# A change to a kernel

A Trainium2 kernel in raw Bass. Each change is traced through the code before it is run; then its result is given, and at the end why.

## The inputs

The reference program's inputs, by name, type and shape:

~~~text
x: float32 [8, 128, 256]
ctx_2048: float32 [8, 128, 256]
mask_SxS2_bc0: bool [128, 128]
mask_BxS2_bk0: bool [8, 128]
g_xattn: float32 [1]
g_ffn: float32 [1]
L0_xattn_Wq: float32 [256, 256]
L0_xattn_bq: float32 [256]
L0_xattn_Wk: float32 [64, 256]
L0_xattn_bk: float32 [64]
L0_xattn_Wv: float32 [64, 256]
L0_xattn_bv: float32 [64]
L0_xattn_Wo: float32 [256, 256]
L0_xattn_bo: float32 [256]
L0_ffn_router_w: float32 [256, 16]
L0_ffn_gate_w: float32 [16, 256, 96]
L0_ffn_up_w: float32 [16, 256, 96]
L0_ffn_down_w: float32 [16, 96, 256]
~~~

## The kernel

This version passes the check below. Parts that the changes do not touch are left out, as marked.

~~~python
import numpy as np
from contextlib import ExitStack
import concourse.bass as bass
from concourse import mybir
P = 128
NB = 8
L = 128
NT = NB * L
D = 256
DC = D // P
HD = 8
G = 8
R = 4
GH = G // 2
QR = GH * HD
NQ = 2
TH = NT // NQ
TPH = NB // NQ
E = 16
F = 96
EPS = 1e-5
BIG = float(2 ** 100)
SCALE = 1.0 / float(np.sqrt(np.float32(HD)))
VW = 32
KR = 3 * QR + 2 * G
KZ = 3
LEAD = 12
CH = NB * G
FT = E * F // P
UL = 3
WR = 3
GUC = 2 * DC * P
C_ID, C_G, C_IOTA, C_EPS, C_MH, C_E, C_N = 0, 128, 144, 160, 168, 176, 180
F32 = mybir.dt.float32
F32R = mybir.dt.float32r
BF16 = mybir.dt.bfloat16
U8 = mybir.dt.uint8
U32 = mybir.dt.uint32
ALU = mybir.AluOpType
ACT = mybir.ActivationFunctionType
X = mybir.AxisListType.X
# ... lines 42 to 54 left out
def expert_rows():
    e = np.arange(2 * E)[:, None] % E
    return (np.arange(FT * P)[None, :] // F == e).astype(np.bool_)
def build(nc, x, ctx_in, m_qk, m_pad, g_x, g_f, Wq, bq, Wk, bk, Wv, bv, Wo, bo, Rw, Gw, Uw, Dw, consts, pick, out):
    es = ExitStack()
    with es:
        def sb(name, shape, dt=F32):
            return es.enter_context(nc.sbuf_tensor(name, shape, dt))
        def sem(name):
            return es.enter_context(nc.semaphore(name))
        cst = sb("cst", [P, C_N])
        ident = cst[:, C_ID:C_ID + P]
        ident_b = sb("ident_b", [P, P], BF16)
        x_sb = sb("x_sb", [P, NB, D])
        xb_sb = sb("xb_sb", [P, NB, D])
# ... lines 70 to 74 left out
        NQW, NKW = DC * D, DC * P
        w_t = sb("w_t", [P, FT * P + NT], F32R)
        wq = [w_t[:, i * NQW:(i + 1) * NQW].rearrange("p (c n) -> p c n", c=DC) for i in range(2)]
        wkv = [w_t[:, 2 * NQW + i * NKW:2 * NQW + (i + 1) * NKW].rearrange("p (c n) -> p c n", c=DC) for i in range(2)]
        wo = [sb(f"wo{i}", [P, DC, D], F32R) for i in range(2)]
# ... lines 80 to 83 left out
        NBC = 2 * R + 3
        bperm = sb("bperm", [NBC, P])
        bias = sb("bias", [P, 16])
        q4 = sb("q4", [P, 2, R, NT], F32R)
        k4 = sb("k4", [P, 2, NT], F32R)
        kz = sb("kz", [P, KZ, G, L], F32R)
        vT = sb("vT", [P, NT])
        vz = sb("vz", [P, NB, G, VW])
        mqk_u = sb("mqk_u", [P, L], U8)
        pad_u = sb("pad_u", [P, NB * L], U8)
        mqk = sb("mqk", [P, L])
        padf = sb("padf", [P, NB * L])
        cmask = sb("cmask", [P, NB, L], BF16)
        bo_b = sb("bo_b", [P, D])
        gate = sb("gate", [P, 2])
        tg = sb("tg", [P, 2])
        stats = sb("stats", [P, NB, 6])
        mv = sb("mv", [P, NB, 2])
        vare = sb("vare", [P, NB])
        rstd = sb("rstd", [P, NB])
        mneg = sb("mneg", [P, R, G])
        mt = sb("mt", [P, R, KR], F32R)
        pT = sb("pT", [P, 2, G // 2, R * L])
        o_sb = sb("o_sb", [P, 2, R * L])
        rden = sb("rden", [P, 2, R, G // 2])
# ... lines 109 to 135 left out
        zero = sb("zero", [P, 1])
        def gu_view(t, flat):
            return t[:].rearrange(flat)[:, 0:WR * GUC].rearrange("p (s m c f) -> p s m c f", s=WR, m=2, c=DC)
        raw_gu = gu_view(c_sb, "p b d -> p (b d)")
        w_gu = [gu_view(t, "p c n -> p (c n)") for t in cT]
        raw_d = padf[:, 0:WR * D].rearrange("p (s n) -> p s n", s=WR)
        w_d = [sb(f"w_d{i}", [P, WR, D], F32R) for i in range(2)]
        bank = [es.enter_context(nc.psum_tensor(f"bank{i}", [P, 512], F32)) for i in range(8)]
# ... lines 144 to 152 left out
        xb_ok = sem("xb_ok")
        kz_ok = sem("kz_ok")
# ... lines 155 to 158 left out
        brow_ok = sem("brow_ok")
        d_q4 = [[sem(f"d_q4_{h}_{r}") for r in range(R)] for h in range(NQ)]
        job_done = sem("job_done")
        job_hi = sem("job_hi")
        job_lo = sem("job_lo")
        q_lo = sem("q_lo")
        k_ok = sem("k_ok")
        v_ok = sem("v_ok")
        mt_ok = sem("mt_ok")
        s_done = sem("s_done")
        max_ok = sem("max_ok")
        m_parts = sem("m_parts")
        st_done = sem("st_done")
        p_done = sem("p_done")
        pv_done = sem("pv_done")
        o_ok = sem("o_ok")
        masks_f = sem("masks_f")
        rw_ok = sem("rw_ok")
        vec = sem("vec")
        tg_ok = sem("tg_ok")
        dif_ok, e2_ok, c2_ok = sem("dif_ok"), sem("e2_ok"), sem("c2_ok")
        w_ok = sem("w_ok")
        wd_ok = sem("wd_ok")
        g_done = sem("g_done")
        u_done = sem("u_done")
        u_free = sem("u_free")
        a_ok = sem("a_ok")
        h_ok = sem("h_ok")
        y_done = sem("y_done")
        fin_ok = sem("fin_ok")
        PHASE_A = [("wkv",), ("c", 0, 0), ("c", 0, 1), ("wq",), ("x", 0, 0), ("x", 0, 1), ("bias",), ("kv", 0),
                   ("q", 0, 0), ("q", 0, 1), ("c", 1, 0), ("c", 1, 1), ("MT", 0)]
        AT_SLOT = {("vn", 0): 0, ("wo",): 8, ("x", 1, 0): 5, ("x", 1, 1): 6,
                   ("kv", 1): 3, ("q", 1, 0): 8, ("q", 1, 1): 11, ("vn", 1): 16}
        NORM_SLOT = {}
        for b in range(NB):
            if b:
                AT_SLOT["MT", b] = G * b - 3
            at = {0: (7, 10, 13, 15, 18, 19), NB - 1: (7, 9, 10, 12, 14, 15)}.get(b, (7, 10, 12, 14, 18, 19))
            for j, k in zip((("TO", b, 0), ("TO", b, 1), ("AT", b), ("WO", b), None, ("YT", b)), at):
                if j:
                    AT_SLOT[j] = G * b + k
                else:
                    NORM_SLOT[b] = G * b + k
        ROUTE = {"SC": (48, 73), "SN": (49, 75), "best": (51, 76), "weights": (53, 77), "CT": (55, 78)}
# ... lines 204 to 206 left out
        ORDER = [(t, h) for h in range(NQ) for t in range(WR)] + [(t, h) for t in range(WR, FT) for h in range(NQ)]
        LASTN = {t: max(n for n, (u, _) in enumerate(ORDER) if u == t) for t in range(FT)}
        UP_SLOT = {0: 64, 1: 66, 2: 70, 3: 74, 4: 76, 5: 78}
        CB_SLOT = {0: 65, 1: 69, 2: 71, 3: 79}
        DOWN_SLOT = {0: 68, 1: 71, 2: 76}
        SLOTS = 82
        for n, s in CB_SLOT.items():
            AT_SLOT["CB", n] = s
        LATER = sorted(AT_SLOT, key=lambda j: AT_SLOT[j])
        LATER += [("CB", n) for n in range(len(CB_SLOT), len(ORDER))]
        JOBS = PHASE_A + LATER
        NA = len(PHASE_A)
        jn = {j: n for n, j in enumerate(JOBS)}
        ALL = (0, 1, 2, 3)
# ... lines 221 to 225 left out
        ln = {j: n for n, j in enumerate(j for j in JOBS if j[0] not in ("MT", "q", "kv"))}
        def emptied(j):
            if j[0] == "MT":
                return mt_ok, j[1] + 1
            if j[0] == "q":
                return q_lo, R * j[1] + 2 * (j[2] + 1)
            if j[0] == "kv":
                return k_ok, 2 * (j[1] + 1)
            return job_lo, ln[j] + 1
        BANK = {j: 2 + n % 6 if n < NA else 6 + n % 2 for n, j in enumerate(JOBS)}
        def jbank(j):
            return bank[BANK[j]]
        def before(j):
            same = [k for k in JOBS[:jn[j]] if BANK[k] == BANK[j]]
            return same[-1] if same else None
        def issued(s):
            return min(CH, LEAD + s + 1)
        def ahead(s):
            return range(issued(s - 1), issued(s))
        def jobs_at(s):
            return [j for j in LATER if AT_SLOT.get(j) == s]
        def takes_at(s):
            return ([(j, (2, 3)) for j in jobs_at(s - 2) if j[0] == "q"] +
                    [(j, (0, 1) if j[0] == "q" else ALL) for j in jobs_at(s - 1)])
        def toks(t):
            return slice(t * L, (t + 1) * L)
        def half(h):
            return slice(h * TH, (h + 1) * TH)
        def pieces(t):
            out_, at = [], P * t
            while at < P * (t + 1):
                e = at // F
                n = min((e + 1) * F, P * (t + 1)) - at
                out_.append((e, at - e * F, at - e * F + n, at - P * t))
                at += n
            return out_
        block = es.enter_context(nc.Block())
        @block.sync
        def _(sp):
            sp.dma_start(x_sb[:, 0:2, :], x[0:2].rearrange("b p d -> p b d")).then_inc(d_x0, 16)
            sp.dma_start(x_sb[:, 2:TPH, :], x[2:TPH].rearrange("b p d -> p b d")).then_inc(d_x, 16)
            sp.dma_start(c_sb[:, 0:TPH, :], ctx_in[0:TPH].rearrange("b p d -> p b d")).then_inc(d_ctx, 16)
            sp.dma_start(wq_n[:], Wq.rearrange("(o p) d -> p o d", p=P)).then_inc(d_wq, 16)
            for hf in range(2):
                sp.dma_start(bperm[hf * R:(hf + 1) * R, 0:QR].rearrange("r (g d) -> r g d", g=GH),
                             bq.rearrange("(h g r d) -> h r g d", h=2, g=GH, r=R)[hf]).then_inc(d_b, 16)
            sp.dma_start(bperm[2 * R:2 * R + 2, 0:QR], bk.rearrange("(h n) -> h n", h=2)).then_inc(d_b, 16)
            sp.dma_start(bperm[NBC - 1:NBC, :].rearrange("a (u n) -> a u n", u=2),
                         bv.rearrange("(a n) -> a n", a=1).unsqueeze(1).to_broadcast([1, 2, 64])).then_inc(d_b, 16)
            sp.dma_start(gate[:, 0:1], g_x.rearrange("(a n) -> a n", a=1).to_broadcast([P, 1])).then_inc(d_gate, 16)
            sp.dma_start(gate[:, 1:2], g_f.rearrange("(a n) -> a n", a=1).to_broadcast([P, 1])).then_inc(d_gate, 16)
            sp.dma_start(bo_b[:], bo.rearrange("(a n) -> a n", a=1).to_broadcast([P, D])).then_inc(d_bo, 16)
            sp.dma_start(pad_u[:], m_pad.rearrange("(a b) k -> a (b k)", a=1).to_broadcast([P, NB * L])).then_inc(d_mask, 16)
            sp.dma_start(mqk_u[:], m_qk).then_inc(d_mask, 16)
            def copy_queries(h):
                for r in range(R):
                    sp.wait_ge(job_hi, hn["q", h, r // 2] + 2 * (r % 2 + 1))
                    sp.dma_start(q4[2 * QR:3 * QR, :, r, half(h)].bitcast(F32),
                                 q4[0:QR, :, r, half(h)].bitcast(F32)).then_inc(d_q4[h][r], 16)
            sp.wait_ge(d_x, 16)
            sp.dma_start(x_sb[:, TPH:NB, :], x[TPH:NB].rearrange("b p d -> p b d")).then_inc(d_x, 16)
            sp.wait_ge(d_ctx, 16)
            sp.dma_start(c_sb[:, TPH:NB, :], ctx_in[TPH:NB].rearrange("b p d -> p b d")).then_inc(d_ctx, 16)
            sp.dma_start(wo_n[:], Wo.rearrange("(o p) d -> p o d", p=P)).then_inc(d_wo, 16)
            sp.dma_start(rw_n[:], Rw.rearrange("(c p) e -> p c e", p=P)).then_inc(d_rw, 16)
            sp.dma_start(pick_n[:], pick).then_inc(d_pick, 16)
            copy_queries(0)
            sp.wait_ge(job_done, jn["c", 1, 1] + 1)
            sp.wait_ge(mask_ok, 1)
            for t in range(FT):
                if t >= WR:
                    sp.wait_ge(wd_ok, t - WR + 1)
                s = t % WR
                for m, W in enumerate((Gw, Uw)):
                    for e, f0, f1, at in pieces(t):
                        sp.dma_start(raw_gu[:, s, m, :, at:at + f1 - f0],
                                     W[e, :, f0:f1].rearrange("(c p) f -> p c f", p=P)).then_inc(d_raw[s], 16)
                sp.dma_start(raw_d[:, s], Dw.rearrange("e f d -> (e f) d")[t * P:(t + 1) * P]).then_inc(d_raw[s], 16)
                if t == WR - 1:
                    copy_queries(1)
            for y in range(NB // 2):
                sp.wait_ge(fin_ok, y + 1)
                sp.dma_start(out[2 * y:2 * y + 2].rearrange("b p d -> p b d"), x_sb[:, 2 * y:2 * y + 2]).then_inc(d_out, 16)
            sp.wait_ge(d_out, 16 * (NB // 2))
        raw_count = []
        for t in range(FT):
            raw_count.append(16 * (2 * len(pieces(t)) + 1) + (raw_count[t - WR] if t >= WR else 0))
        @block.gpsimd
        def _(pool):
            n_own = [0]
            def step(ins):
                n_own[0] += 1
                ins.then_inc(pool_step, 1)
                pool.wait_ge(pool_step, n_own[0])
            def inverse_deviation(k, t0, n):
                pool.wait_ge(var_ok, k + 1)
                step(pool.tensor_tensor(vare[:, t0:t0 + n], mv[:, t0:t0 + n, 1], cst[:, C_EPS:C_EPS + n], ALU.add))
                pool.tensor_tensor(rstd[:, t0:t0 + n], vare[:, t0:t0 + n], cst[:, C_MH:C_MH + n],
                                   ALU.pow).then_inc(rstd_ok, 1)
            pool.memset(k4[:].bitcast(F32), 1.0)
            pool.memset(zero[:], 0.0).then_inc(pool_init, 1)
            pool.memset(vz[:], 0.0).then_inc(pool_init, 1)
            pool.wait_ge(d_cst, 16)
            inverse_deviation(0, 0, TPH)
            pool.wait_ge(pool_init, 2)
            pool.memset(vz[:, :, :, HD:HD + 1], 1.0)
            pool.memset(mt[:].bitcast(F32), 0.0)
            pool.tensor_copy(ident_b[:], ident).then_inc(pool_init, 1)
            def separate_keys(b):
                if b >= KZ:
                    pool.wait_ge(st_done, G * (b - KZ + 1))
                s = b % KZ
                for hf in range(2):
                    if b == 0:
                        pool.wait_ge(k_ok, hf + 1)
                    g = slice(GH * hf, GH * (hf + 1))
                    ins = pool.tensor_tensor(
                        kz[0:KR, s, g],
                        k4[0:KR, hf, toks(b)].bitcast(F32).unsqueeze(1).to_broadcast([KR, GH, L]),
                        cst[0:KR, C_G + GH * hf:C_G + GH * (hf + 1)].unsqueeze(2).to_broadcast([KR, GH, L]), ALU.mult)
                    ins.then_inc(kz_ok, 1)
            pool.wait_ge(masks_f, 2)
            pool.tensor_tensor(cmask[:], padf[:].rearrange("p (b k) -> p b k", b=NB),
                               mqk[:].unsqueeze(1).to_broadcast([P, NB, L]), ALU.add).then_inc(mask_ok, 1)
            separate_keys(0)
            separate_keys(1)
            separate_keys(2)
            inverse_deviation(1, TPH, TPH)
            pool.wait_ge(tg_ok, 1)
            pool.wait_ge(d_bo, 16)
            step(pool.tensor_tensor(bo_b[:], bo_b[:], tg[:, 0:1].to_broadcast([P, D]), ALU.mult))
            pool.wait_ge(d_x, 32)
            pool.tensor_tensor(xb_sb[:], x_sb[:], bo_b[:].unsqueeze(1).to_broadcast([P, NB, D]), ALU.add).then_inc(xb_ok, 1)
            def split_weights(t):
                s = t % WR
                pool.wait_ge(d_raw[s], raw_count[t])
                if t == 0:
                    pool.wait_ge(job_done, jn["kv", 1] + 1)
                gu = raw_gu[:, s]
                if t >= WR:
                    pool.wait_ge(u_done, LASTN[t - WR] + 1)
                step(pool.tensor_tensor(w_gu[0][:, s], gu, zero[:].unsqueeze(2).unsqueeze(3).to_broadcast([P, 2, DC, P]), ALU.add))
                pool.tensor_tensor(w_gu[1][:, s], gu, w_gu[0][:, s].bitcast(F32), ALU.subtract).then_inc(w_ok, 1)
                if t >= WR:
                    pool.wait_ge(y_done, 2 * (LASTN[t - WR] + 1))
                step(pool.tensor_tensor(w_d[0][:, s], raw_d[:, s], zero[:].to_broadcast([P, D]), ALU.add))
                pool.tensor_tensor(w_d[1][:, s], raw_d[:, s], w_d[0][:, s].bitcast(F32), ALU.subtract).then_inc(wd_ok, 1)
            for b in range(NB):
                if b + KZ < NB:
                    if b + KZ == TPH:
                        pool.wait_ge(*emptied(("kv", 1)))
                    separate_keys(b + KZ)
                if b == 1:
                    pool.memset(rw[0][:].bitcast(F32), 0.0)
                    pool.memset(rw[1][:].bitcast(F32), 0.0).then_inc(pool_init, 1)
                    pool.wait_ge(job_done, jn["q", 1, 1] + 1)
                    step(pool.memset(w_t[:, 0:FT * P + NT].bitcast(F32), 0.0))
                    pool.wait_ge(d_pick, 16)
                    pool.tensor_copy(pick_r[0:2 * E], pick_n[:]).then_inc(pick_ok, 1)
                if b in (3, 4, 5):
                    split_weights(b - 3)
                inverse_deviation(NQ + b, b, 1)
                if b in (TPH, NB - 1):
                    h = b // (NB - 1)
                    t4 = slice(h * TPH, (h + 1) * TPH)
                    pool.wait_ge(dif_ok, h + 1)
                    pool.tensor_tensor(e2[:, t4], cst[:, C_E:C_E + TPH], dif[:, t4], ALU.pow).then_inc(e2_ok, 1)
            for t in range(WR, FT):
                split_weights(t)
        @block.scalar
        def _(sc):
            sc.dma_start(cst[:], consts).then_inc(d_cst, 16)
            sc.dma_start(wkv_n[0:64, :], Wk).then_inc(d_wkv, 16)
            sc.dma_start(wkv_n[64:128, :], Wv).then_inc(d_wkv, 16)
            def high(j, parts=ALL):
                sc.wait_ge(job_done, jn[j] + 1)
                ps, k = jbank(j), j[0]
                if k == "wkv":
                    ins = nc.scalar.copy(wkv[0], ps[:, 0:NKW].rearrange("p (c n) -> p c n", c=DC))
                elif k == "wq":
                    for c in range(DC):
                        ins = nc.scalar.copy(wq[0][:, c].rearrange("p (r g d) -> p r g d", r=R, g=G),
                                             ps[:, c * D:(c + 1) * D].rearrange("p (g r d) -> p r g d", g=G, r=R))
                elif k == "wo":
# ... lines 410 to 427 left out
                elif k == "MT":
                    rows = slice(3 * QR, KR)
                    src = ps[rows, :].rearrange("p (r q) -> p r q", r=R)
                    nc.scalar.copy(q4[rows, 0, :, toks(j[1])], src)
                    nc.scalar.copy(q4[rows, 1, :, toks(j[1])], src).then_inc(mt_ok, 1)
                    return
                elif k == "AT":
# ... lines 435 to 440 left out
            def take_values(h):
                nc.scalar.activation(vT[64:128, half(h)], jbank(("kv", h))[64:128, :], ACT.Identity,
                                     bias=bias[64:128, NBC - 1:NBC]).then_inc(v_ok, 1)
            for j in PHASE_A:
                if j == ("kv", 0):
                    sc.wait_ge(d_gate, 32)
                    nc.scalar.activation(tg[:], gate[:], ACT.Tanh).then_inc(tg_ok, 1)
                    sc.wait_ge(*emptied(("bias",)))
                if j in hn:
                    high(j)
# ... lines 451 to 453 left out
            def copy_o(b, hf):
                sc.wait_ge(pv_done, 2 * b + hf + 1)
                if b:
                    sc.wait_ge(job_done, jn["TO", b - 1, hf] + 1)
                nc.scalar.copy(o_sb[:, hf], bank[4 + hf][:]).then_inc(o_ok, 1)
            def silu(n):
                sc.wait_ge(g_done, n + 1)
                if n >= 2:
                    sc.wait_ge(u_free, n - 1)
                nc.scalar.activation(act_g[:, n % 2], bank[0][:], ACT.Silu).then_inc(a_ok, 1)
            for s in range(SLOTS):
# ... lines 465 to 469 left out
                if s < CH:
                    b, i = s // G, s % G
                    sc.wait_ge(st_done, s + 1)
                    if b and i % 4 == 0:
                        sc.wait_ge(pv_done, 2 * (b - 1) + i // 4 + 1)
                    nc.scalar.activation(pT[:, i // 4, i % 4, :], bank[2 + s % 2][:], ACT.Exp,
                                         scale=SCALE).then_inc(p_done, 1)
                if s % G == 6 and s < CH:
                    copy_o(s // G, 0)
# ... lines 479 to 486 left out
        def _(ve):
            n_own = [0]
            def own(ins):
                n_own[0] += 1
                return ins.then_inc(vec, 1)
            def settle():
                ve.wait_ge(vec, n_own[0])
            def statistics(t0, n):
                for t in range(t0, t0 + n):
                    own(nc.vector.bn_stats(stats[:, t], x_sb[:, t]))
                settle()
                for t in range(t0, t0 + n):
                    ins = nc.vector.bn_aggr(mv[:, t], stats[:, t])
                ins.then_inc(var_ok, 1)
            def normalise(k, t0, n):
                ve.wait_ge(rstd_ok, k + 1)
                for t in range(t0, t0 + n):
                    ins = nc.vector.tensor_scalar(xn[:, t], x_sb[:, t], mv[:, t, 0:1], rstd[:, t:t + 1],
                                                  ALU.subtract, ALU.mult)
                ins.then_inc(xn_ok, 1)
            def minus(dst, ps, hi):
                return nc.vector.tensor_tensor(dst, ps, hi.bitcast(F32), ALU.subtract)
            def minus_biased(dst, ps, col, hi):
                return nc.vector.scalar_tensor_tensor(dst, ps, col, hi.bitcast(F32), ALU.add, ALU.subtract)
            def take(j, parts=ALL):
                ps, k = jbank(j), j[0]
                ve.wait_ge(job_done, jn[j] + 1)
                if j in hn and k not in ("q", "kv"):
                    ve.wait_ge(job_hi, hn[j] + 1)
                if k == "bias":
                    ins = nc.vector.tensor_copy(bias[:, 0:NBC], ps[:, 0:NBC])
                elif k == "wkv":
                    ins = minus(wkv[1], ps[:, 0:NKW].rearrange("p (c n) -> p c n", c=DC), wkv[0])
                elif k == "wq":
                    for c in range(DC):
                        ins = minus(wq[1][:, c].rearrange("p (r g d) -> p r g d", r=R, g=G),
                                    ps[:, c * D:(c + 1) * D].rearrange("p (g r d) -> p r g d", g=G, r=R),
                                    wq[0][:, c].rearrange("p (r g d) -> p r g d", r=R, g=G))
                elif k == "wo":
                    ins = minus(wo[1][:], ps[:].rearrange("p (c n) -> p c n", c=DC), wo[0][:])
                elif k in ("c", "x"):
                    t = cT if k == "c" else xT
                    ins = minus(t[1][:, j[2], half(j[1])], ps[:], t[0][:, j[2], half(j[1])])
                elif k == "kv":
                    s = half(j[1])
                    for hf in range(2):
                        ve.wait_ge(job_hi, hn[j] + hf + 1)
                        nc.vector.tensor_copy(k4[QR:2 * QR, hf, s], k4[0:QR, hf, s].bitcast(F32))
                        minus_biased(k4[2 * QR:3 * QR, hf, s], ps[QR * hf:QR * (hf + 1), :],
                                     bias[0:QR, 2 * R + hf:2 * R + hf + 1], k4[0:QR, hf, s]).then_inc(k_ok, 1)
                    return
                elif k == "vn":
# ... lines 539 to 550 left out
                elif k == "TO":
                    _, b, hf = j
                    v = ps[:].rearrange("p (r j c) -> p r j c", r=R, c=VW)
                    if b:
                        ve.wait_ge(*emptied(("TO", b - 1, hf)))
                        ve.wait_ge(job_done, jn["AT", b - 1] + 1)
                    own(nc.vector.reciprocal(rden[:, hf], v[:, :, :, HD]))
                    settle()
                    a = an[:, 4 * hf:4 * hf + 4].rearrange("p j r d -> p r j d")
                    ins = nc.vector.tensor_tensor(a, v[:, :, :, 0:HD], rden[:, hf].unsqueeze(3).to_broadcast([P, R, 4, HD]),
                                                  ALU.mult)
                elif k == "AT":
                    ins = minus(aT[1][:], ps[:, 0:D].rearrange("p (c q) -> p c q", c=DC), aT[0][:])
                elif k == "WO":
                    b = j[1]
                    if b == 0:
                        ve.wait_ge(xb_ok, 1)
                    ins = nc.vector.scalar_tensor_tensor(x_sb[:, b], ps[:, 0:D], tg[:, 0:1], xb_sb[:, b], ALU.mult, ALU.add)
                elif k == "YT":
                    s = toks(j[1])
                    ins = minus(xT[1][:, :, s], ps[:, 0:D].rearrange("p (c q) -> p c q", c=DC), xT[0][:, :, s])
                elif k == "SC":
                    ins = nc.vector.tensor_copy(s16[0:E, half(j[1])], ps[0:E, :])
                elif k == "SN":
                    t = slice(j[1] * TPH, (j[1] + 1) * TPH)
                    ins = nc.vector.tensor_copy(sn[:, t], ps[:, 0:TPH * E].rearrange("p (b e) -> p b e", b=TPH))
                elif k == "CT":
                    ins = nc.vector.tensor_copy(cwT[0:2 * E, half(j[1])], ps[0:2 * E, :])
                ins.then_inc(job_lo, 1)
                if k == "WO":
                    ve.wait_ge(*emptied(j))
                    statistics(j[1], 1)
            ve.wait_ge(d_x0, 16)
# ... lines 584 to 590 left out
            ins.then_inc(var_ok, 1)
            take(("wkv",))
            normalise(0, 0, TPH)
            take(("c", 0, 0))
            take(("c", 0, 1))
            take(("wq",))
            ve.wait_ge(d_b, 64)
            nc.vector.tensor_copy(bperm[0:2 * R + 2, QR:P].rearrange("p (u n) -> p u n", n=QR),
                                  bperm[0:2 * R + 2, 0:QR].unsqueeze(1).to_broadcast([2 * R + 2, P // QR - 1, QR])).then_inc(brow_ok, 1)
            take(("x", 0, 0))
            take(("x", 0, 1))
            ve.wait_ge(d_mask, 32)
            nc.vector.tensor_scalar(mqk[:], mqk_u[:], -BIG, None, ALU.mult).then_inc(masks_f, 1)
            nc.vector.tensor_scalar(padf[:], pad_u[:], -BIG, None, ALU.mult).then_inc(masks_f, 1)
            take(("bias",))
            take(("kv", 0))
            take(("q", 0, 0))
            def row_max(n):
                r, hf = n % G // 2, n % 2
                ve.wait_ge(s_done, n + 1)
                if n >= G:
                    ve.wait_ge(m_parts, n // G)
                nc.vector.tensor_reduce(mneg[:, r, 4 * hf:4 * hf + 4], bank[n % 2][:].rearrange("p (g k) -> p g k", g=4),
                                        X, ALU.max, negate=True).then_inc(max_ok, 1)
            def max_parts(b):
                ve.wait_ge(max_ok, G * (b + 1))
                if b:
                    ve.wait_ge(job_done, jn["MT", b - 1] + 1)
                else:
                    ve.wait_ge(pool_init, 3)
                own(nc.vector.tensor_copy(mt[:, :, 3 * QR:3 * QR + G], mneg[:]))
                settle()
                nc.vector.tensor_tensor(mt[:, :, 3 * QR + G:KR], mneg[:], mt[:, :, 3 * QR:3 * QR + G].bitcast(F32), ALU.subtract).then_inc(m_parts, 1)
            def best_two(h):
                ve.wait_ge(*emptied(("SN", h)))
                tiles = range(h * TPH, (h + 1) * TPH)
                t4 = slice(h * TPH, (h + 1) * TPH)
                for t in tiles:
                    own(nc.vector.max(top[:, t], sn[:, t]))
                settle()
                nc.vector.tensor_tensor(dif[:, t4], top[:, t4, 1], top[:, t4, 0], ALU.subtract).then_inc(dif_ok, 1)
                for t in tiles:
                    own(nc.vector.max_index(topi[:, t], top[:, t], sn[:, t]))
# ... lines 634 to 640 left out
            def expert_weights(h):
# ... lines 642 to 656 left out
                settle()
                nc.vector.tensor_tensor(c2[:, t4, 1], comb[:, t4], c2[:, t4, 0].bitcast(F32), ALU.subtract).then_inc(c2_ok, 1)
            def gated(n):
                ve.wait_ge(a_ok, n + 1)
                ve.wait_ge(u_done, n + 1)
                if n == 0:
                    ve.wait_ge(pv_done, 2 * NB)
                if n >= UL:
                    ve.wait_ge(job_lo, ln["CB", n - UL] + 1)
                nc.vector.tensor_tensor(h_su[:, n % UL], act_g[:, n % 2], bank[1][:], ALU.mult).then_inc(u_free, 1)
            def weigh(n):
                j = ("CB", n)
                ve.wait_ge(u_free, n + 1)
                ve.wait_ge(job_done, jn[j] + 1)
                if n:
                    ve.wait_ge(h_ok, n)
                nc.vector.tensor_tensor(h_all, h_su[:, n % UL], jbank(j)[:], ALU.mult).then_inc(job_lo, 1)
                ve.wait_ge(*emptied(j))
                if n >= 2:
                    ve.wait_ge(y_done, 2 * (n - 1))
                own(nc.vector.tensor_copy(hh[:, n % 2], h_all))
                settle()
                nc.vector.tensor_tensor(hl[:, n % 2], h_all, hh[:, n % 2].bitcast(F32), ALU.subtract).then_inc(h_ok, 1)
            take(("q", 0, 1), (0, 1))
            for n in range(G):
# ... lines 682 to 690 left out
            for s in range(SLOTS):
                if s == 0:
                    statistics(TPH, TPH)
                if s == 20:
# ... lines 695 to 697 left out
                    settle()
                    nc.vector.tensor_tensor(rw[1][:, :, 0:E], rw_n[:], rw[0][:, :, 0:E].bitcast(F32), ALU.subtract).then_inc(rw_ok, 1)
                for j, parts in takes_at(s):
                    if j[0] == "CB":
# ... lines 702 to 726 left out
            for y in range(NB // 2):
                ve.wait_ge(y_done, 2 * (len(ORDER) - NQ + y // 2) + y % 2 + 1)
                for t in (2 * y, 2 * y + 1):
                    ins = nc.vector.tensor_tensor(x_sb[:, t], bank[2 + y][:, t % 2 * D:(t % 2 + 1) * D], x_sb[:, t], ALU.add)
                ins.then_inc(fin_ok, 1)
        @block.tensor
        def _(pe):
            def mm(dst, a, b, start, stop):
                return nc.tensor.matmul(dst, a, b, start=start, stop=stop, skip_group_check=True)
            def three(dst, st, mv_, chunks, first=True):
                terms = [(st[0], mv_[0]), (st[0], mv_[1]), (st[1], mv_[0])]
                last = None
                for c in range(chunks):
                    for k, (a, b) in enumerate(terms):
                        last = mm(dst, a(c), b(c), first and c == 0 and k == 0, c == chunks - 1 and k == 2)
                return last
            def job(j):
                if before(j) is not None:
                    pe.wait_ge(*emptied(before(j)))
                    if before(j)[0] == "kv":
                        pe.wait_ge(v_ok, before(j)[1] + 1)
                ps, k = jbank(j), j[0]
                if k == "bias":
                    pe.wait_ge(brow_ok, 1)
                    pe.wait_ge(d_cst, 16)
                    ins = nc.tensor.transpose(ps[:, 0:NBC], bperm[:], ident[0:NBC, 0:NBC])
                elif k == "wkv":
                    pe.wait_ge(d_wkv, 32)
                    for c in range(DC):
                        ins = nc.tensor.transpose(ps[:, c * P:(c + 1) * P], wkv_n[:, c * P:(c + 1) * P], ident)
                elif k in ("wq", "wo"):
                    src = wq_n if k == "wq" else wo_n
                    pe.wait_ge(d_wq if k == "wq" else d_wo, 16)
                    for c in range(DC):
                        for o in range(DC):
                            ins = nc.tensor.transpose(ps[:, c * D + o * P:c * D + (o + 1) * P],
                                                      src[:, o, c * P:(c + 1) * P], ident)
                elif k in ("c", "x"):
                    _, h, c = j
# ... lines 766 to 777 left out
                elif k == "kv":
                    pe.wait_ge(*emptied(("c", j[1], 1)))
                    ins = three(ps[:], [lambda c, i=i: wkv[i][:, c] for i in range(2)],
                                [lambda c, i=i: cT[i][:, c, half(j[1])] for i in range(2)], DC)
                elif k == "q":
                    pe.wait_ge(*emptied(("x", j[1], 1)))
                    ins = three(ps[:], [lambda c, i=i: wq[i][:, c, j[2] * P:(j[2] + 1) * P] for i in range(2)],
                                [lambda c, i=i: xT[i][:, c, half(j[1])] for i in range(2)], DC)
# ... lines 786 to 793 left out
                elif k == "AT":
                    pe.wait_ge(*emptied(("TO", j[1], 1)))
                    a = an[:].rearrange("p g r d -> p (g r d)")
                    for c in range(DC):
                        ins = nc.tensor.transpose(ps[:, c * L:(c + 1) * L], a[:, c * P:(c + 1) * P], ident)
                elif k == "WO":
                    pe.wait_ge(*emptied(("AT", j[1])))
                    ins = three(ps[:, 0:D], [lambda c, i=i: aT[i][:, c] for i in range(2)],
                                [lambda c, i=i: wo[i][:, c] for i in range(2)], DC)
                elif k == "YT":
                    pe.wait_ge(xn_ok, NQ + j[1] + 1)
                    for c in range(DC):
                        ins = nc.tensor.transpose(ps[:, c * L:(c + 1) * L], xn[:, j[1], c * P:(c + 1) * P], ident)
                elif k == "SC":
                    pe.wait_ge(*emptied(("YT", (j[1] + 1) * TPH - 1)))
                    pe.wait_ge(rw_ok, 1)
                    ins = three(ps[:], [lambda c, i=i: rw[i][:, c] for i in range(2)],
                                [lambda c, i=i: xT[i][:, c, half(j[1])] for i in range(2)], DC)
                elif k == "SN":
                    pe.wait_ge(*emptied(("SC", j[1])))
                    for t in range(TPH):
                        ins = nc.tensor.transpose(ps[:, t * E:(t + 1) * E], s16[0:E, toks(j[1] * TPH + t)], ident[0:E, 0:E])
# ... lines 816 to 820 left out
                elif k == "CB":
                    t, h = ORDER[j[1]]
                    pe.wait_ge(*emptied(("CT", h)))
                    pe.wait_ge(pick_ok, 1)
                    ins = mm(ps[:], pick_r[:, t * P:(t + 1) * P], cwT[:, half(h)], True, True)
# ... lines 826 to 828 left out
            def scores_q(n):
                b, r, hf = n // G, n % G // 2, n % 2
                if n >= 2:
                    pe.wait_ge(max_ok, n - 1)
                if n % G < 2:
                    pe.wait_ge(kz_ok, 2 * b + hf + 1)
                if b % TPH == 0 and hf == 0:
                    pe.wait_ge(q_lo, R * (b // TPH) + r + 1)
                    pe.wait_ge(d_q4[b // TPH][r], 16)
                s, g4, ps = b % KZ, slice(4 * hf, 4 * hf + 4), bank[n % 2]
                mm(ps[:], q4[0:3 * QR, hf, r, toks(b)], kz[0:3 * QR, s, g4].rearrange("p g k -> p (g k)"), True, False)
                mm(ps[:], ident_b[:], cmask[:, b].unsqueeze(1).to_broadcast([P, 4, L]), False, True).then_inc(s_done, 1)
            def scores_k(n):
                b, g = n // G, n % G
                if n >= 2:
                    pe.wait_ge(p_done, n - 1)
                if g == 0:
                    pe.wait_ge(*emptied(("MT", b)))
                s, ps = b % KZ, bank[2 + n % 2][:].rearrange("p (r q) -> p r q", r=R)
                mm(ps, cmask[:, b], ident_b[:].unsqueeze(1).to_broadcast([P, R, L]), True, False)
                mm(ps, kz[0:KR, s, g], q4[0:KR, g // GH, :, toks(b)], False, True).then_inc(st_done, 1)
            def weigh_values(b, hf):
                pe.wait_ge(p_done, G * b + 4 * hf + 4)
                if b:
                    pe.wait_ge(o_ok, 2 * (b - 1) + hf + 1)
                for j in range(4):
                    ins = mm(bank[4 + hf][VW * j:VW * (j + 1), :], vz[:, b, 4 * hf + j], pT[:, hf, j], True, True)
                ins.then_inc(pv_done, 1)
            def up(n):
                t, h = ORDER[n]
                s = t % WR
                pe.wait_ge(w_ok, t + 1)
                pe.wait_ge(*emptied(("YT", (h + 1) * TPH - 1)))
                if n == 0:
                    pe.wait_ge(max_ok, CH)
                for m, done, free in ((0, g_done, a_ok), (1, u_done, u_free)):
                    if n:
                        pe.wait_ge(free, n)
                    three(bank[m][:], [lambda c, i=i: w_gu[i][:, s, m, c] for i in range(2)],
                          [lambda c, i=i: xT[i][:, c, half(h)] for i in range(2)], DC).then_inc(done, 1)
            def down(n):
# ... lines 870 to 873 left out
                if n == 0:
                    pe.wait_ge(p_done, CH)
                    pe.wait_ge(o_ok, 2 * NB)
                for u in range(TPH):
# ... lines 878 to 910 left out
_INS = ['x', 'ctx_2048', 'mask_SxS2_bc0', 'mask_BxS2_bk0', 'g_xattn', 'g_ffn', 'L0_xattn_Wq', 'L0_xattn_bq',
        'L0_xattn_Wk', 'L0_xattn_bk', 'L0_xattn_Wv', 'L0_xattn_bv', 'L0_xattn_Wo', 'L0_xattn_bo',
        'L0_ffn_router_w', 'L0_ffn_gate_w', 'L0_ffn_up_w', 'L0_ffn_down_w']
def kernel(**inputs):
# ... lines 915 to 918 left out
    for name in _INS:
        a = np.ascontiguousarray(inputs[name])
        arrays[f"in_{name}"] = a
        args.append(nc.dram_tensor(f"in_{name}", a.shape, mybir.dt.from_np(a.dtype), kind="ExternalInput").ap())
    c = shape_constants()
    arrays["shape_constants"] = c
    args.append(nc.dram_tensor("shape_constants", c.shape, F32, kind="ExternalInput").ap())
    c = expert_rows()
    arrays["expert_rows"] = c
    args.append(nc.dram_tensor("expert_rows", c.shape, U8, kind="ExternalInput").ap())
    args.append(nc.dram_tensor("out_0", (NB, L, D), F32, kind="ExternalOutput").ap())
# ... lines 930 to 933 left out
~~~

## The check

Each version is built for the chip and then run in the instruction-level simulator with its race detector on. The run must end, and the outputs must be finite and agree with the reference within bounds. A version can fail by a data race, a semaphore race, a deadlock, NaN or inf, wrong values, a read of memory that it has not written, or a refusal by the build. The simulator fills memory that was never written with NaN and refuses most reads of bytes that still belong to an earlier tile. The race detector takes semaphore waits and drains, with what follows from them, as order. Queue order serves between TensorE's matmuls and transposes, except in the row-tile case below; on another engine it does not order a compute instruction's write after an earlier compute instruction's read, whatever the distance. It also counts as data races, when nothing orders them, two engines on one PSUM bank and 32-partition quadrant, reads included; two matmuls from different row tiles of one tiling mode into one bank and quadrant; and two Pool instructions in which different Q7 cores both read or both write the same 16 partitions, the cores being counted from each operand's start partition. A wait on an engine's compute instruction covers its earlier compute instructions. Most reads of SBUF or PSUM bytes last written under another tensor's name are refused, padding included.

## Change 1, to the kernel above

~~~diff
--- before.py
+++ after.py
@@ -25,6 +25,7 @@
 KR = 3 * QR + 2 * G
 KZ = 3
 LEAD = 12
+CLIPPED = (0, 2, 4, 6)
 CH = NB * G
 FT = E * F // P
 UL = 3
@@ -94,6 +95,11 @@
         mqk = sb("mqk", [P, L])
         padf = sb("padf", [P, NB * L])
         cmask = sb("cmask", [P, NB, L], BF16)
+        pad8_u = sb("pad8_u", [NB, L], U8)
+        pad8 = sb("pad8", [NB, L])
+        cap_q = sb("cap_q", [P, L])
+        cap_p = sb("cap_p", [P, NB])
+        cap = sb("cap", [P, NB, L])
         bo_b = sb("bo_b", [P, D])
         gate = sb("gate", [P, 2])
         tg = sb("tg", [P, 2])
@@ -170,6 +176,9 @@
         m_parts = sem("m_parts")
         st_done = sem("st_done")
         p_done = sem("p_done")
+        clip_ok = sem("clip_ok")
+        cap_ok = sem("cap_ok")
+        d_pad8 = sem("d_pad8")
         pv_done = sem("pv_done")
         o_ok = sem("o_ok")
         masks_f = sem("masks_f")
@@ -186,8 +195,11 @@
         h_ok = sem("h_ok")
         y_done = sem("y_done")
         fin_ok = sem("fin_ok")
-        PHASE_A = [("wkv",), ("c", 0, 0), ("c", 0, 1), ("wq",), ("x", 0, 0), ("x", 0, 1), ("bias",), ("kv", 0),
+        PHASE_A = [("wkv",), ("c", 0, 0), ("c", 0, 1), ("wq",), ("x", 0, 0), ("x", 0, 1), ("bias",), ("mask",), ("kv", 0),
                    ("q", 0, 0), ("q", 0, 1), ("c", 1, 0), ("c", 1, 1), ("MT", 0)]
+        CLIPS = [n for n in range(CH) if n % G in CLIPPED]
+        def clips_before(n):
+            return sum(m < n for m in CLIPS)
         AT_SLOT = {("vn", 0): 0, ("wo",): 8, ("x", 1, 0): 5, ("x", 1, 1): 6,
                    ("kv", 1): 3, ("q", 1, 0): 8, ("q", 1, 1): 11, ("vn", 1): 16}
         NORM_SLOT = {}
@@ -277,6 +289,7 @@
             sp.dma_start(bo_b[:], bo.rearrange("(a n) -> a n", a=1).to_broadcast([P, D])).then_inc(d_bo, 16)
             sp.dma_start(pad_u[:], m_pad.rearrange("(a b) k -> a (b k)", a=1).to_broadcast([P, NB * L])).then_inc(d_mask, 16)
             sp.dma_start(mqk_u[:], m_qk).then_inc(d_mask, 16)
+            sp.dma_start(pad8_u[:], m_pad).then_inc(d_pad8, 16)
             def copy_queries(h):
                 for r in range(R):
                     sp.wait_ge(job_hi, hn["q", h, r // 2] + 2 * (r % 2 + 1))
@@ -331,67 +344,92 @@
             pool.memset(vz[:, :, :, HD:HD + 1], 1.0)
             pool.memset(mt[:].bitcast(F32), 0.0)
             pool.tensor_copy(ident_b[:], ident).then_inc(pool_init, 1)
-            def separate_keys(b):
+            def separate_keys(b, hf):
                 if b >= KZ:
                     pool.wait_ge(st_done, G * (b - KZ + 1))
+                if b == TPH:
+                    pool.wait_ge(*emptied(("kv", 1)))
                 s = b % KZ
-                for hf in range(2):
-                    if b == 0:
-                        pool.wait_ge(k_ok, hf + 1)
-                    g = slice(GH * hf, GH * (hf + 1))
-                    ins = pool.tensor_tensor(
-                        kz[0:KR, s, g],
-                        k4[0:KR, hf, toks(b)].bitcast(F32).unsqueeze(1).to_broadcast([KR, GH, L]),
-                        cst[0:KR, C_G + GH * hf:C_G + GH * (hf + 1)].unsqueeze(2).to_broadcast([KR, GH, L]), ALU.mult)
-                    ins.then_inc(kz_ok, 1)
+                if b == 0:
+                    pool.wait_ge(k_ok, hf + 1)
+                g = slice(GH * hf, GH * (hf + 1))
+                pool.tensor_tensor(
+                    kz[0:KR, s, g],
+                    k4[0:KR, hf, toks(b)].bitcast(F32).unsqueeze(1).to_broadcast([KR, GH, L]),
+                    cst[0:KR, C_G + GH * hf:C_G + GH * (hf + 1)].unsqueeze(2).to_broadcast([KR, GH, L]),
+                    ALU.mult).then_inc(kz_ok, 1)
+            def clip(n):
+                pool.wait_ge(p_done, n + 1)
+                p = pT[:, n % G // 4, n % 4].rearrange("p (r q) -> p r q", r=R)
+                pool.tensor_tensor(p, p, cap[:, n // G].unsqueeze(1).to_broadcast([P, R, L]), ALU.min).then_inc(clip_ok, 1)
             pool.wait_ge(masks_f, 2)
             pool.tensor_tensor(cmask[:], padf[:].rearrange("p (b k) -> p b k", b=NB),
                                mqk[:].unsqueeze(1).to_broadcast([P, NB, L]), ALU.add).then_inc(mask_ok, 1)
-            separate_keys(0)
-            separate_keys(1)
-            separate_keys(2)
+            for b in range(KZ):
+                for hf in range(2):
+                    separate_keys(b, hf)
+            pool.wait_ge(*emptied(("mask",)))
+            step(pool.tensor_tensor(cap[:], cap_q[:].unsqueeze(1).to_broadcast([P, NB, L]),
+                                    cap_p[:].unsqueeze(2).to_broadcast([P, NB, L]), ALU.min))
             inverse_deviation(1, TPH, TPH)
             pool.wait_ge(tg_ok, 1)
             pool.wait_ge(d_bo, 16)
             step(pool.tensor_tensor(bo_b[:], bo_b[:], tg[:, 0:1].to_broadcast([P, D]), ALU.mult))
             pool.wait_ge(d_x, 32)
-            pool.tensor_tensor(xb_sb[:], x_sb[:], bo_b[:].unsqueeze(1).to_broadcast([P, NB, D]), ALU.add).then_inc(xb_ok, 1)
-            def split_weights(t):
+            for b in range(2):
+                pool.tensor_tensor(xb_sb[:, b], x_sb[:, b], bo_b[:], ALU.add).then_inc(xb_ok, 1)
+            def split_hi(t):
                 s = t % WR
                 pool.wait_ge(d_raw[s], raw_count[t])
                 if t == 0:
                     pool.wait_ge(job_done, jn["kv", 1] + 1)
-                gu = raw_gu[:, s]
                 if t >= WR:
                     pool.wait_ge(u_done, LASTN[t - WR] + 1)
-                step(pool.tensor_tensor(w_gu[0][:, s], gu, zero[:].unsqueeze(2).unsqueeze(3).to_broadcast([P, 2, DC, P]), ALU.add))
-                pool.tensor_tensor(w_gu[1][:, s], gu, w_gu[0][:, s].bitcast(F32), ALU.subtract).then_inc(w_ok, 1)
+                step(pool.tensor_tensor(w_gu[0][:, s], raw_gu[:, s],
+                                        zero[:].unsqueeze(2).unsqueeze(3).to_broadcast([P, 2, DC, P]), ALU.add))
+            def split_lo(t):
+                s = t % WR
+                pool.tensor_tensor(w_gu[1][:, s], raw_gu[:, s], w_gu[0][:, s].bitcast(F32), ALU.subtract).then_inc(w_ok, 1)
+            def split_down(t):
+                s = t % WR
                 if t >= WR:
                     pool.wait_ge(y_done, 2 * (LASTN[t - WR] + 1))
                 step(pool.tensor_tensor(w_d[0][:, s], raw_d[:, s], zero[:].to_broadcast([P, D]), ALU.add))
                 pool.tensor_tensor(w_d[1][:, s], raw_d[:, s], w_d[0][:, s].bitcast(F32), ALU.subtract).then_inc(wd_ok, 1)
-            for b in range(NB):
-                if b + KZ < NB:
-                    if b + KZ == TPH:
-                        pool.wait_ge(*emptied(("kv", 1)))
-                    separate_keys(b + KZ)
-                if b == 1:
+            for s in range(CH + G):
+                b, i = s // G, s % G
+                if i < 2 and b and b + KZ - 1 < NB:
+                    separate_keys(b + KZ - 1, i)
+                if s < CH and i in CLIPPED:
+                    clip(s)
+                if i == 4 and b + 2 < NB:
+                    pool.tensor_tensor(xb_sb[:, b + 2], x_sb[:, b + 2], bo_b[:], ALU.add).then_inc(xb_ok, 1)
+                if s == 10:
                     pool.memset(rw[0][:].bitcast(F32), 0.0)
                     pool.memset(rw[1][:].bitcast(F32), 0.0).then_inc(pool_init, 1)
+                if s == 13:
                     pool.wait_ge(job_done, jn["q", 1, 1] + 1)
                     step(pool.memset(w_t[:, 0:FT * P + NT].bitcast(F32), 0.0))
+                if s == 14:
                     pool.wait_ge(d_pick, 16)
                     pool.tensor_copy(pick_r[0:2 * E], pick_n[:]).then_inc(pick_ok, 1)
-                if b in (3, 4, 5):
-                    split_weights(b - 3)
-                inverse_deviation(NQ + b, b, 1)
-                if b in (TPH, NB - 1):
-                    h = b // (NB - 1)
+                if b in (2, 4, 6) and i == 3:
+                    split_hi(b // 2 - 1)
+                if b in (2, 4, 6) and i == 5:
+                    split_lo(b // 2 - 1)
+                if b in (3, 5, 7) and i == 3:
+                    split_down(b // 2 - 1)
+                if b and i == 7:
+                    inverse_deviation(NQ + b - 1, b - 1, 1)
+                if s in (ROUTE["best"][0] + 1, CH + G - 1):
+                    h = s // CH
                     t4 = slice(h * TPH, (h + 1) * TPH)
                     pool.wait_ge(dif_ok, h + 1)
                     pool.tensor_tensor(e2[:, t4], cst[:, C_E:C_E + TPH], dif[:, t4], ALU.pow).then_inc(e2_ok, 1)
             for t in range(WR, FT):
-                split_weights(t)
+                split_hi(t)
+                split_lo(t)
+                split_down(t)
         @block.scalar
         def _(sc):
             sc.dma_start(cst[:], consts).then_inc(d_cst, 16)
@@ -515,6 +553,9 @@
                     ve.wait_ge(job_hi, hn[j] + 1)
                 if k == "bias":
                     ins = nc.vector.tensor_copy(bias[:, 0:NBC], ps[:, 0:NBC])
+                elif k == "mask":
+                    nc.vector.tensor_scalar(cap_q[:], ps[:, 0:L], -1.0, BIG, ALU.is_ge, ALU.mult)
+                    ins = nc.vector.tensor_scalar(cap_p[:], ps[:, L:L + NB], -1.0, BIG, ALU.is_ge, ALU.mult)
                 elif k == "wkv":
                     ins = minus(wkv[1], ps[:, 0:NKW].rearrange("p (c n) -> p c n", c=DC), wkv[0])
                 elif k == "wq":
@@ -563,8 +604,7 @@
                     ins = minus(aT[1][:], ps[:, 0:D].rearrange("p (c q) -> p c q", c=DC), aT[0][:])
                 elif k == "WO":
                     b = j[1]
-                    if b == 0:
-                        ve.wait_ge(xb_ok, 1)
+                    ve.wait_ge(xb_ok, b + 1)
                     ins = nc.vector.scalar_tensor_tensor(x_sb[:, b], ps[:, 0:D], tg[:, 0:1], xb_sb[:, b], ALU.mult, ALU.add)
                 elif k == "YT":
                     s = toks(j[1])
@@ -601,8 +641,11 @@
             take(("x", 0, 1))
             ve.wait_ge(d_mask, 32)
             nc.vector.tensor_scalar(mqk[:], mqk_u[:], -BIG, None, ALU.mult).then_inc(masks_f, 1)
+            ve.wait_ge(d_pad8, 16)
+            nc.vector.tensor_scalar(pad8[:], pad8_u[:], -BIG, None, ALU.mult).then_inc(cap_ok, 1)
             nc.vector.tensor_scalar(padf[:], pad_u[:], -BIG, None, ALU.mult).then_inc(masks_f, 1)
             take(("bias",))
+            take(("mask",))
             take(("kv", 0))
             take(("q", 0, 0))
             def row_max(n):
@@ -750,6 +793,11 @@
                     pe.wait_ge(brow_ok, 1)
                     pe.wait_ge(d_cst, 16)
                     ins = nc.tensor.transpose(ps[:, 0:NBC], bperm[:], ident[0:NBC, 0:NBC])
+                elif k == "mask":
+                    pe.wait_ge(masks_f, 1)
+                    pe.wait_ge(cap_ok, 1)
+                    nc.tensor.transpose(ps[:, 0:L], mqk[:], ident)
+                    ins = nc.tensor.transpose(ps[:, L:L + NB], pad8[:], ident[0:NB, 0:NB])
                 elif k == "wkv":
                     pe.wait_ge(d_wkv, 32)
                     for c in range(DC):
@@ -845,10 +893,13 @@
                 if g == 0:
                     pe.wait_ge(*emptied(("MT", b)))
                 s, ps = b % KZ, bank[2 + n % 2][:].rearrange("p (r q) -> p r q", r=R)
-                mm(ps, cmask[:, b], ident_b[:].unsqueeze(1).to_broadcast([P, R, L]), True, False)
-                mm(ps, kz[0:KR, s, g], q4[0:KR, g // GH, :, toks(b)], False, True).then_inc(st_done, 1)
+                clip = n % G in CLIPPED
+                if not clip:
+                    mm(ps, cmask[:, b], ident_b[:].unsqueeze(1).to_broadcast([P, R, L]), True, False)
+                mm(ps, kz[0:KR, s, g], q4[0:KR, g // GH, :, toks(b)], clip, True).then_inc(st_done, 1)
             def weigh_values(b, hf):
                 pe.wait_ge(p_done, G * b + 4 * hf + 4)
+                pe.wait_ge(clip_ok, clips_before(G * b + 4 * hf + 4))
                 if b:
                     pe.wait_ge(o_ok, 2 * (b - 1) + hf + 1)
                 for j in range(4):
~~~

### Trace

1. Hunks in order.
- `CLIPPED` names groups 0, 2, 4, 6.
- New SBUF: `pad8_u`, `pad8`, `cap_q`, `cap_p`, `cap`.
- New semaphores: `clip_ok`, `cap_ok`, `d_pad8`.
- Job `("mask",)` enters `PHASE_A`, so job numbers and banks after it shift.
- One more SP DMA, into `pad8_u`.
- Pool: `separate_keys` per half, new `clip`, `cap` built, `xb_sb` per block, weight splitting in three parts, and the block loop becomes 72 slots.
- Vector: `take(("mask",))`, a wait `xb_ok >= b + 1`, and `pad8`.
- PE: two transposes for the mask job, the mask matmul skipped for clipped groups, and a `clip_ok` wait before values are weighed.

2. Space. The growth per partition is 128 + 512 + 512 + 32 + 4096 = 5280 bytes. Several allocations are left out, so no total can be formed. The printed tensors come to about 135 KB against about 208 KB usable.

3. Banks. With `2 + n % 6`, the new PHASE_A is wkv 2, c00 3, c01 4, wq 5, x00 6, x01 7, bias 2, mask 3, kv0 4, q00 5, q01 6, c10 7, c11 2, MT0 3. NA is 14, so later jobs start at bank 6, where the previous user is q01 (`q_lo >= 4`); the next, on bank 7, follows c10. `job` computes `before(j)` from the same map, so job-to-job reuse follows the shift.

4. Which fixed users meet the shifted banks?
- `scores_k(0)` writes bank 2, last used by c11; `scores_k(1)` writes bank 3, last used by MT0. The only relevant wait is `emptied(("MT", 0))`, that is `mt_ok >= 1`. It covers MT0's scalar reads and, on Scalar, the earlier c11 copy if `high` does it.
- Vector's c11 read is covered if MT0 follows `max_parts(0)` and c11 is taken before it. Those takes and MT's wait lie in left-out lines. The PHASE_A order puts c11 ahead of MT0, which is consistent with cover.
- `weigh_values(0, 0)` writes bank 4, formerly q00 and now kv0. It waits `p_done >= 4`. Scalar's `take_values(0)` precedes the exps in program order, and Vector's kv0 take precedes all of row_max. That closes.

5. The mask job. PE waits `masks_f >= 1` and `cap_ok >= 1`. Vector makes `mqk`, then `pad8`, then `padf`, and only then takes bias and mask, so PE's bias job, which waits `brow_ok` (signalled earlier), cannot form a cycle. All increments of `masks_f` come from Vector in order. `mqk` [128,128] goes to columns 0–127 and `pad8` [8,128] to columns 128–135: 544 bytes of one bank. Bank 3's earlier user c00 is waited for through `before`. Both transposes begin at row 0, so they do not lie in disjoint row tiles. The Trainium skill says a PE transpose writes the input dtype uncast, so fp32 is legal here.

6. Is "mask" counted rightly in `job_lo`? `ln` includes every job but MT, q and kv. Vector takes bias, mask, then kv, matching the order. Whether `hn` includes it is in a left-out line; no guess is made.

7. Cap values. `tensor_scalar(..., -1.0, BIG, is_ge, mult)` gives 2^100 where the mask is 0 (the product -0.0 is >= -1) and 0 where it is -2^100. The transpose makes `cap_q[k, q]`, and `cap_p[k, b]` is per key. `scores_k` has keys on partitions and `(r q)` free, so `cap[:, b]` broadcast over r fits. Pool waits `emptied(("mask",))` before reading; that increment is on the second Vector instruction and covers the first. `step` orders `cap` before the clips. All operands are SBUF.

8. Score values. For clipped groups the unmasked score less the row maximum goes through exp. The maximum still comes from `scores_q` with `cmask` added. Kept entries are at most about 1 and stay under 2^100; masked ones become 0 by `min`. The matmul start flag is `clip`, True exactly where the mask matmul is skipped, so the bank is begun anew.

9. What if a row has every key masked? Then the maximum is -2^100, the unmasked score plus 2^100 drives exp to infinity, and `min` with cap 0 makes every weight 0. The denominator column, ones in `vz`, is then 0, and `reciprocal` gives infinity. Before, such a row gave exp(0), uniform weights. Whether the masks contain such a row is not in the code: `m_qk` and `m_pad` are inputs. This remains open, and it hits only if such inputs occur.

10. `pT` ordering. `clip(n)` waits `p_done >= n + 1`. `weigh_values(b, hf)` waits `clips_before(8b + 4hf + 4)`: for b=0 hf=0 that is 2 (clips 0, 2); for b=3 hf=1 it is 16; for b=7 hf=1 it is 32, all of them. The next exp on that half waits `pv_done`, hence the clip. In-place `min` on Pool keeps every core on its own partitions.

11. Keys. Blocks 0–2 come first; then b = 1..5 give blocks 3..7 at slots 8b and 8b+1. `kz_ok` order is still half 0, half 1. Block 3 at Pool slot 8 waits `st_done >= 8`, and PE needs it at slot 24 - 12 = 12. Block 7 comes at Pool slot 40, needed at PE slot 44. Block 4 keeps the kv1 wait. No cycle appears, since Pool at slot 39 needs only WO 3, taken by Vector at slot 39.

12. `xb_sb`. Two blocks precede the loop, then b = 0..5 at i = 4 yield blocks 2..7: eight increments. WO b waits `b + 1`, which also orders Pool's read of `x_sb[:, b]` before Vector overwrites it.

13. Deviations. b = 1..8 at i = 7 give indices 2..9 for blocks 0..7. The first waits for statistics of WO 0 (PE slot 15, Vector slot 16); Pool slot 15 held there delays clip 16, needed for block 2, and what else follows on Pool. The last, slot 71, needs WO 7 (slot 68). `e2` runs at slots 52 and 71 with h = 0 and 1. Clip 52 comes before the `dif_ok` wait, and earlier value work needs clips only up to 50. No cycle is seen.

14. Weight splits. Slots 19, 21, 27 do t = 0; 35, 37, 43 do t = 1; 51, 53, 59 do t = 2. The `step` in `split_hi` orders the low part. SP reuses a raw slot on `wd_ok`, which covers all three parts. The `w_t` memset at slot 13 keeps its q(1,1) wait, and `pick_r` follows its `step`. The `rstd_ok` increments from slot 15 on then carry the memset to Vector before CT's writes.

15. Weighing. No printed line gives a certain race or cycle. The riskiest new access is Pool's in-place write to `pT` between Scalar and PE, closed by `pe.wait_ge(clip_ok, clips_before(...))`. Remaining doubts are a fully masked row (NaN), c11's bank 2 through left-out lines, and the unseen `hn`. A pass is the likelier forecast.

Verdict before the run: it passes the check (chance of passing: 66 in 100).

### Result

The version was refused by the build.

~~~text
AssertionError: tensor_tensor on nc.gpsimd: min with in0 dt.float32, in1 dt.float32 and out dt.float32 has no Pool-engine datapath: with a floating-point out the Pool engine runs only pow, or add, subtract and mult on floating-point inputs (neuron-cc: NCC_IBIR766 "the Pool engine only supports pow/add/subtract/mult for float TensorTensor", or NCC_IXCG966 / NCC_IXCG083 when in0 is a 32- or 64-bit integer); use nc.vector.tensor_tensor
  line 981, in kernel: build(nc, *args)
  line 326, in build: @block.gpsimd
  line 372, in _: step(pool.tensor_tensor(cap[:], cap_q[:].unsqueeze(1).to_broadcast([P, NB, L]),
~~~

## Trying a fix

The build refuses `min` in a `tensor_tensor` on `nc.gpsimd` with float32 inputs and output: with a floating-point output Pool has only `pow`, or `add`, `subtract` and `mult` on floats. The traceback names the `cap[:]` line, built before the slot loop; `clip(n)` has the same slip on `pT` and would be refused next. Both lines come from the change. A repair needs an allowed operation that keeps clipping on Pool. `mult` by a factor of 1 for kept keys and 0 for masked ones does that. The factors must change too: `BIG` is 2^100, so a kept key would get 2^200, beyond float32. Hence `cap_q` and `cap_p` take 1.0 in place of `BIG`. Moving `min` to Vector would give up the division of work.

~~~diff
--- before.py
+++ after.py
@@ -362,5 +362,5 @@
                 pool.wait_ge(p_done, n + 1)
                 p = pT[:, n % G // 4, n % 4].rearrange("p (r q) -> p r q", r=R)
-                pool.tensor_tensor(p, p, cap[:, n // G].unsqueeze(1).to_broadcast([P, R, L]), ALU.min).then_inc(clip_ok, 1)
+                pool.tensor_tensor(p, p, cap[:, n // G].unsqueeze(1).to_broadcast([P, R, L]), ALU.mult).then_inc(clip_ok, 1)
             pool.wait_ge(masks_f, 2)
             pool.tensor_tensor(cmask[:], padf[:].rearrange("p (b k) -> p b k", b=NB),
@@ -371,5 +371,5 @@
             pool.wait_ge(*emptied(("mask",)))
             step(pool.tensor_tensor(cap[:], cap_q[:].unsqueeze(1).to_broadcast([P, NB, L]),
-                                    cap_p[:].unsqueeze(2).to_broadcast([P, NB, L]), ALU.min))
+                                    cap_p[:].unsqueeze(2).to_broadcast([P, NB, L]), ALU.mult))
             inverse_deviation(1, TPH, TPH)
             pool.wait_ge(tg_ok, 1)
@@ -555,6 +555,6 @@
                     ins = nc.vector.tensor_copy(bias[:, 0:NBC], ps[:, 0:NBC])
                 elif k == "mask":
-                    nc.vector.tensor_scalar(cap_q[:], ps[:, 0:L], -1.0, BIG, ALU.is_ge, ALU.mult)
-                    ins = nc.vector.tensor_scalar(cap_p[:], ps[:, L:L + NB], -1.0, BIG, ALU.is_ge, ALU.mult)
+                    nc.vector.tensor_scalar(cap_q[:], ps[:, 0:L], -1.0, 1.0, ALU.is_ge, ALU.mult)
+                    ins = nc.vector.tensor_scalar(cap_p[:], ps[:, L:L + NB], -1.0, 1.0, ALU.is_ge, ALU.mult)
                 elif k == "wkv":
                     ins = minus(wkv[1], ps[:, 0:NKW].rearrange("p (c n) -> p c n", c=DC), wkv[0])
~~~

Pool then runs only `mult` in both places, as it does for `kz`, and the masks multiply to exactly 0 or 1. No count, wait or tensor size changes. The new risk is infinity times 0, a NaN, where a masked score exceeds the row maximum so far that `Exp` overflows; ordinary scores should not. A row with every key masked would end in NaN with `min` as well. The left-out `hn` and a shifted bank remain possible second faults. Chance of passing: 77 in 100.

The patched version failed with a data race.

~~~text
PsumBankConflict: PSUM bank conflict (core 0): PE WRITE(bank2) and the earlier DVE READ(bank2) both use PSUM bank 2, partitions 0-31, and nothing orders them: the earlier instruction is DVE instruction #54 and engine PE is only synchronized with DVE instructions through #50. Two engines may not access one 2048-byte PSUM bank within the same 32-partition quadrant at the same time, reads included and whether or not their bytes overlap (here partitions 0-127 on DVE and 0-127 on PE): the bank is one single-ported RAM per partition and the hardware does not arbitrate. On trn2 the NEFF runs to completion and NRT reports TRAINIUM_NC_ERROR_TYPE_PSUM_COLLISION (NRT_EXEC_COMPLETED_WITH_ERR, code 1004), a colliding read can return corrupted data and a colliding Activation or DVE write is mostly dropped; measured for every pairing of a PE write, an Activation read or write and a DVE read or write in one block, clean across quadrants and across banks. Order the two with a semaphore wait, or put them on different banks. (neuron-cc's scheduler fences such pairs, in a pass concourse does not run; Ti
~~~

### A second try, on top of the first

The first fault is gone: the build accepts `mult`, and a collision it hid now shows. PE writes bank 2 while DVE instruction #54 reads it, and PE is ordered only through #50. Step 4 left this pair open. The new `("mask",)` job moves `("c", 1, 1)` from bank 7 to bank 2 and `("MT", 0)` from 2 to 3. `scores_k(0)` writes bank 2, but waits only for `mt_ok`, whose Scalar copies do not cover Vector's later read for c11. That #54 is this read is likely; the takes are left out. The earlier bank 2 reader, `bias`, is already waited for through `before`. A repair can order Vector's c11 take before `scores_k(0)`: `emptied(("c", 1, 1))` does so. Banks 3 to 7 keep their waits. The message is cut at its end.

~~~diff
--- before.py
+++ after.py
@@ -893,4 +893,6 @@
                 if g == 0:
                     pe.wait_ge(*emptied(("MT", b)))
+                if n == 0:
+                    pe.wait_ge(*emptied(("c", 1, 1)))
                 s, ps = b % KZ, bank[2 + n % 2][:].rearrange("p (r q) -> p r q", r=R)
                 clip = n % G in CLIPPED
~~~

The wait on `job_lo` covers Vector's c11 read, and `mt_ok` still covers Scalar's reads, so bank 2 is free at the first transposed score. The new risk is a cycle, if Vector takes c11 only after a row maximum whose scores PE issues later; the gap from #50 to #54 points to a take among the first maxima, within `LEAD`. Faults further on, in the Pool slots or the masks, have not been reached yet. Chance of passing: 76 in 100.

The patched version passed the check.

The pass confirms that `ALU.mult` with factors of 0 and 1 is accepted and that the `emptied(("c", 1, 1))` wait removes the collision; nothing was run on a chip. Together they cure both faults. That #54 is the c11 read rested on left-out takes. The numbers #50 and #54 do not by themselves place that take among the row maxima, as the second try had it; the pass shows only that the new wait closes no cycle. `scores_k(0)` may no longer overlap Vector's c11 take. The pass does not show what infinity times 0 does to a fully masked row.

## Why change 1 failed

The refusal's rule comes from the message: Pool's operation and dtypes are judged together. The printed Pool `tensor_tensor` lines kept to it before the change.

The second rule is the check's: two engines on one PSUM bank and quadrant need an order, reads included. `before(j)` supplies it between jobs, but `scores_k` is no job and names only `("MT", 0)`. Before the change that was bank 2's last job, so `mt_ok` covered its reader, Scalar. The inserted job left `("c", 1, 1)` last there, which Vector reads too, and an `mt_ok` from Scalar does not carry that read. The added wait does.

On a chip. The build refuses this version, so no program exists and nothing reaches a chip.

The trace in hindsight. The forecast of a pass was wrong, and for the refusal the gap is in steps 7 and 10: what they say of memory and partitions holds, but it is not enough. Step 7 notes "All operands are SBUF", which tests the memory and not the operation. Step 10 notes that the in-place `min` keeps every core on its own partitions. Neither asked whether Pool has `min` on fp32. The printed code gave a warning: the Pool `tensor_tensor` lines printed before the change use add, subtract, mult or pow, and `ALU.min` is new on that engine.

Step 4 found the right pair for the second fault and a condition that would have covered it, that c11 be taken before `max_parts(0)`. It then took the order of `PHASE_A` as consistent with cover, though that list does not place Vector's takes against its row maxima. Step 15 kept the doubt but gave the write to `pT` as the riskiest access, for its ordering.

Step 9's doubt about a fully masked row is not settled by these results. In the patched version such a row would meet infinity times 0, so the question stays there.

To carry over. When a change gives a Pool `tensor_tensor` an ALU operation that the kernel never used on that engine, check operation and dtypes together: by the message, a floating-point out allows only pow, add, subtract and mult. When an inserted job shifts a rotation of PSUM banks, name for each fixed user of a bank the new last reader on every engine, and the wait that covers it.
